# A change to a kernel

A Trainium2 kernel in raw Bass. Each change is traced through the code before it is run; then its result is given, and at the end why.

## The inputs

From the reference program:

~~~python
kernel_name = 'mk_adj_preln_d2_adj_r2_14fe14'
_drawn_inputs = setup_inputs
def setup_inputs(seed: int=0):
    np.random.seed(seed)
    _w = jnp.asarray
    def _rec_inputs():
        import jax
        import jax.numpy as jnp
        _gk = jax.random.key(seed)
        x = 7.22e-05 + 1 * jax.random.normal(jax.random.fold_in(_gk, 1), (8, 2048, 128), jnp.float32)
        _a = jax.random.bernoulli(jax.random.fold_in(_gk, 2), 0.0078125, (2048, 2048))
        _a = jnp.logical_or(_a, jnp.swapaxes(_a, -1, -2))
        _a = jnp.logical_or(_a, jnp.eye(2048, dtype=bool))
        _af = _a.astype(jnp.float32)
        _af = _af * jax.random.uniform(jax.random.fold_in(_gk, 3), (2048, 2048), jnp.float32, 0.05, 0.119748)
        adj = _af
        return (x, adj)
    x, adj = _rec_inputs()
    def _L0_gnn_setup():
        import jax, jax.numpy as jnp
        import numpy as np
        B, N, F_IN, F_OUT = (8, 2048, 128, 128)
        key = jax.random.key(seed)
        k1, k2, k3 = jax.random.split(key, 3)
        H = jax.random.normal(k1, (B, N, F_IN), dtype=jnp.float32)
        W = jax.random.normal(k2, (F_IN, F_OUT), dtype=jnp.float32) * (1.0 / np.sqrt(F_IN))
        A = jax.random.normal(k3, (N, N), dtype=jnp.float32) * (1.414 * np.sqrt(2.0 / (N + N)))
        return {'H': H, 'W': W, 'A': A}
    _L0_gnn_all = _L0_gnn_setup()
    _L0_gnn_in = {k: v for k, v in _L0_gnn_all.items() if k in ('W',)}
    del _L0_gnn_all
    def _L1_gnn_setup():
        import jax, jax.numpy as jnp
        import numpy as np
        B, J, F_IN, F_OUT = (8192, 17, 128, 128)
        key = jax.random.key(seed)
        k1, k2, k3, k4 = jax.random.split(key, 4)
        gain = 1.414
        bound = gain * np.sqrt(6.0 / (F_IN + F_OUT))
        W = jax.random.uniform(k2, (3, F_IN, F_OUT), dtype=jnp.float32, minval=-bound, maxval=bound)
        stdv = 1.0 / np.sqrt(F_OUT)
        bias = jax.random.uniform(k4, (F_OUT,), dtype=jnp.float32, minval=-stdv, maxval=stdv)
        return {'x': jax.random.normal(k1, (B, J, F_IN), dtype=jnp.float32), 'W': W, 'adj': jax.random.uniform(k3, (J, J), dtype=jnp.float32), 'bias': bias}
    _L1_gnn_all = _L1_gnn_setup()
    _L1_gnn_in = {k: v for k, v in _L1_gnn_all.items() if k in ('W', 'bias')}
    del _L1_gnn_all
    return {'x': x, 'adj': adj, 'L0_gnn_W': _L0_gnn_in['W'], 'L1_gnn_W': _L1_gnn_in['W'], 'L1_gnn_bias': _L1_gnn_in['bias']}
def setup_inputs(seed=0):
    import zlib
    import numpy as np
    out = dict(_drawn_inputs(seed))
    spreads = {}
    factors = {}
    for name, (base, spread) in spreads.items():
        noise = np.random.default_rng([zlib.crc32(name.encode()), seed]).standard_normal(out[name].shape)
        drawn = base * np.exp(spread * noise) if base else spread * noise
        out[name] = jnp.asarray(drawn.astype(out[name].dtype))
    for name, factor in factors.items():
        out[name] = (out[name] * factor).astype(out[name].dtype)
    return out
~~~

## The kernel

This version passes the check below. Parts that the changes do not touch are left out, as marked.

~~~python
import numpy as np
from contextlib import ExitStack
import concourse.bass as bass
from concourse import mybir
F32 = mybir.dt.float32
F32R = mybir.dt.float32r
ALU = mybir.AluOpType
ACT = mybir.ActivationFunctionType
AX = mybir.AxisListType
P = 128
B, N, F = 8, 2048, 128
NB = N // P
HB = B // 2
W = HB * F
NQ = 4
Q = N // NQ
EPS = 1e-5
L1 = 2 * NB
LAST = 4 * NB
class Step:
    def __init__(self, i, c):
        self.i, self.c = i, c
    def of(self, mul, add):
        return mul * self.c + add if self.i is None else self.i * (2 * mul) + (mul * self.c + add)
    def pair(self, shift, mul):
        k = mul * ((self.c + shift) // 2)
        return k if self.i is None else self.i * mul + k
def wait(eng, sem, value):
# ... lines 29 to 35 stand in the diff
                body(Step(i, c))
# ... lines 37 to 43 stand in the diff
    single(30, 31, 32, 33)
    loop(34, 46)
    single(46, 47, 48, 49)
    loop(50, 62)
    single(62, 63)
def build(nc, x, adj, w_l0, w_l1, bias, out):
    s_dram = nc.dram_tensor("s_dram", (NB, P, N), F32, kind="Internal").ap()
    at_dram = nc.dram_tensor("at_dram", (NB, P, N + P), F32, kind="Internal").ap()
    t_dram = nc.dram_tensor("t_dram", (L1, P, W), F32, kind="Internal").ap()
    g_dram = nc.dram_tensor("g_dram", (L1, P, 2 * W), F32, kind="Internal").ap()
    xv = x.rearrange("(h b) (n p) f -> h n p b f", b=HB, p=P)
    ov = out.rearrange("(h b) (n p) f -> h n p b f", b=HB, p=P)
    rows_v = adj.rearrange("(n p) m -> n p m", p=P)
    cols_v = adj.rearrange("(j p) (n c) -> n p j c", p=P, c=P)
    ctx = ExitStack()
    with ctx:
        def sb(name, shape, dt=F32, at=ctx):
            return at.enter_context(nc.sbuf_tensor(name, shape, dt))
        def sems(*names):
            return [ctx.enter_context(nc.semaphore(n)) for n in names]
        def many(name, n):
            return [ctx.enter_context(nc.semaphore(f"{name}{k}")) for k in range(n)]
# ... lines 66 to 69 left out
        Xh = sb("Xh", [P, NB, W], F32R)
        with ExitStack() as early:
            hst = sb("hst", [P, NB, W], at=early)
            rowb = sb("rowb", [P, 3, N], at=early)
            colb = sb("colb", [P, 3, N], at=early)
            sring = sb("sring", [P, 4, 4 * P], at=early)
            drow = sb("drow", [P, NB, NQ + 1], at=early)
            n0s = [Norm(f"n{u}", early, 2 * HB) for u in range(3)]
        Xl = sb("Xl", [P, NB, W], F32R)
        Yh = sb("Yh", [P, NB, W], F32R)
        Yl = sb("Yl", [P, NB, W], F32R)
        Lh = sb("Lh", [P, NQ, Q], F32R)
        Ll = sb("Ll", [P, NQ, Q], F32R)
        C = sb("C", [P, NQ, Q])
        with ExitStack() as layer0:
            R = sb("R", [P, NQ, Q], at=layer0)
        lx = sb("lx", [P, P])
        lxh, lxl = sb("lxh", [P, P], F32R), sb("lxl", [P, P], F32R)
        g2 = sb("g2", [P, W])
# ... lines 89 to 95 stand in the diff
        h2 = sb("h2", [P, W])
        x1 = sb("x1", [P, 2, W])
        xe = sb("xe", [P, W])
        xp = sb("xp", [P, W])
        g12 = sb("g12", [P, 2, W])
        W0 = sb("W0", [P, F])
        Wh, Wl = sb("Wh", [P, 3 * F], F32R), sb("Wl", [P, 3 * F], F32R)
        biasb = sb("biasb", [P, F])
        ident = sb("ident", [P, P])
        dmid = sb("dmid", [P, P])
        scal = sb("scal", [P, 4, NB])
        cur_e, cur_g = sb("cur_e", [P, 4]), sb("cur_g", [P, 4])
# ... lines 108 to 111 left out
        ne, npn = Norm("ne"), Norm("np")
        psAcc = ctx.enter_context(nc.psum_tensor("psAcc", [P, 2, W], F32))
        psA = ctx.enter_context(nc.psum_tensor("psA", [P, 2, 4 * P], F32))
        psZ = ctx.enter_context(nc.psum_tensor("psZ", [P, W], F32))
        psW = ctx.enter_context(nc.psum_tensor("psW", [P, W], F32))
        psG = ctx.enter_context(nc.psum_tensor("psG", [P, 2, 512], F32))
        ld_row, ld_col, ld_first = many("ld_row", 3), many("ld_col", 3), many("ld_first", NQ)
        ld_x0 = many("ld_x0_", NB)
        ld_c, ld_r, st_s = many("ld_c", NQ), many("ld_r", NQ), many("st_s", NQ)
        st_at, st_t, ld_t, st_o = many("st_at", 2), many("st_t", 2), many("ld_t", 2), many("st_o", 2)
        ld_w, ld_diag, ld_bias, ld_xe, ld_xp, st_g, ld_g2, ld_lx = sems(
# ... lines 123 to 128 stand in the diff
        rT, S_ok, at_ok, lhi, llo, used = sems("rT", "S_ok", "at_ok", "lhi", "llo", "used")
        mk_c, mk_s, mk_ok = sems("mk_c", "mk_s", "mk_ok")
        prep_hi, prep_lo, gpre_lo = sems("prep_hi", "prep_lo", "gpre_lo")
        t0, t0_ok, w0_ok = sems("t0", "t0_ok", "w0_ok")
        yT, yT_ok, yw_ok = sems("yT", "yT_ok", "yw_ok")
        cur_ok, hsum, z_ok, r1_ok, x1_ok = sems("cur_ok", "hsum", "z_ok", "r1_ok", "x1_ok")
# ... lines 135 to 137 left out
        p_st, p_mv, p_ve, p_rs, p_nm, p_h = sems("p_st", "p_mv", "p_ve", "p_rs", "p_nm", "p_h")
        lxh_ok, lxl_ok, g2h_ok, g2l_ok, slot_hi, slot_lo, acc1, o_ok = sems(
            "lxh_ok", "lxl_ok", "g2h_ok", "g2l_ok", "slot_hi", "slot_lo", "acc1", "o_ok")
        CH0 = [(k, g) for k in reversed(range(NB)) for g in range(k // 4 + 1)]
# ... lines 142 to 145 left out
        FIRST0 = [CH0.index((NB - 1 - i, 0)) for i in range(NB)] + [len(CH0)]
        TILES_WITH = [2, 2, 2, 2, 1, 2, 1, 1, 2, 1, 0, 0, 0, 0, 0, 0]
        TURN_AT = [8, 10, 15, 16, 21, 22, 27, 28, 31, 32, 35, 36, 37, 38, 39, 39]
        SCALE_AT = [12, 13, 19, 20, 25, 26, 31, 32, 35, 36, 39]
# ... lines 150 to 155 stand in the diff
            return [e for e, tiles in enumerate(GROUPS) if node(j) in tiles][0]
        def part(s, q):
            return NQ - 1 - q if s.c == 0 else q
# ... lines 159 to 168 stand in the diff
        def step_wait(eng, sem, value):
            eng.wait_ge(const0, 1)
            wait(eng, sem, value)
        block = ctx.enter_context(nc.Block())
        @block.sync
        def _(sp):
# ... lines 175 to 189 left out
            def load0(i):
                k = NB - 1 - i
                if i >= 3:
                    sp.wait_ge(p0S, FIRST0[i - 2])
                sp.dma_start(rowb[:, i % 3, 0:(k + 1) * P], rows_v[k, :, 0:(k + 1) * P]).then_inc(ld_row[i % 3], 16)
                if k:
                    sp.dma_start(colb[:, i % 3, 0:k * P].rearrange("p (j c) -> p j c", c=P),
                                 cols_v[k, :, 0:k, :]).then_inc(ld_col[i % 3], 16)
# ... lines 198 to 212 stand in the diff
                    if s.c == NB:
                        sp.wait_ge(st_s[q], 16 * NB)
                    sp.dma_start(C[:, q, :], strip(s_dram, s, NB, q)).then_inc(ld_c[q], 16)
                else:
                    if s.c == L1:
                        for p in range(2):
                            sp.wait_ge(st_at[p], 16 * NB // 2)
                    back = L1 if s.c < L1 + NB else L1 + NB
                    sp.dma_start(C[:, q, :], strip(at_dram, s, back, q)).then_inc(ld_c[q], 16)
# ... lines 222 to 236 stand in the diff
                p = c % 2
                nxt = Step(t.i, c + 1)
                if c > L1:
# ... lines 240 to 248 stand in the diff
                    if q == 1 and c >= L1 + 2:
                        load_t(t)
                    if q == 2 and c == 0:
                        sp.dma_start(blocks(xe[:, :]), xv[0, 0]).then_inc(ld_xe, 16)
                    if q == 2 and L1 <= c < LAST - 1:
                        step_wait(sp, lxl_ok, t.of(1, 1 - L1))
# ... lines 255 to 300 left out
        def _(pe):
            mm = nc.tensor.matmul
            pe.wait_ge(ident_ok, 2)
            pe.wait_ge(const0, 2)
            def columns0(e):
                tiles = [m for m in GROUPS[e] if m < NB - 1]
                dst = psW if e < len(GROUPS) - 1 else psAcc[:, 1, :]
                pe.wait_ge(p0C, ADDS0[FIRST0[NB - 1 - tiles[0]]] + 1)
                wait(pe, d_cols, e)
                if e == len(GROUPS) - 1:
                    pe.wait_ge(t0_ok, NB)
                for i, m in enumerate(tiles):
                    last = nc.tensor.transpose(dst[:, i * P:(i + 1) * P], colacc[:, m * P:(m + 1) * P], ident[:, :])
                last.then_inc(p0D, 1)
            def by_W0(dst, src):
                for b in range(HB):
                    f = slice(b * F, (b + 1) * F)
                    last = mm(dst[:, f], src[:, f], W0[:, :], start=True, stop=True)
                return last
            def turn0(j):
                pe.wait_ge(s0_h, j + 1)
# ... lines 322 to 331 stand in the diff
                    done = j - 3 if j >= 14 else j - 1
                    wait(pe, prep_hi, done)
# ... lines 334 to 344 stand in the diff
                if i == 0:
                    pe.wait_ge(ld_first[g], 32)
                elif g == 0:
# ... lines 348 to 353 left out
                for j in range(4 * g, min(4 * g + 4, k + 1)):
                    src = rowb[:, i % 3, j * P:(j + 1) * P] if j == k else colb[:, i % 3, j * P:(j + 1) * P]
                    last = nc.tensor.transpose(psA[:, n % 2, (j - 4 * g) * P:(j - 4 * g + 1) * P], src, ident[:, :])
                last.then_inc(p0T, 1)
                for e in range(len(COLS_AT)):
                    if COLS_AT[e] == n:
                        columns0(e)
                for j in range(NB):
                    if TURN_AT[j] == n:
                        turn0(j)
# ... lines 364 to 387 stand in the diff
                    wait(pe, prep_hi, t.of(1, NB - 1))
                    wait(pe, prep_lo, t.of(1, NB - 1))
                    by_W0(psW[:, :], yTs).then_inc(yw_ok, 1)
                if k == 7 and 2 <= c < L1 + 2:
                    wait(pe, h2_ok, t.of(1, -1))
                    if c <= NB:
                        wait(pe, yT_ok, t.of(1, 0))
# ... lines 395 to 404 stand in the diff
                        wait(pe, hTlo, t.of(1, -1))
                    else:
                        wait(pe, yT_ok, t.of(1, 0))
                    turn(xp, yT)
                if k in (11, 14) and 2 <= c < L1 + 2:
# ... lines 410 to 412 left out
                    for b in ((0, 1) if k == 11 else (2, 3)):
                        f = slice(b * F, (b + 1) * F)
                        wait(pe, gev, t.of(4, -8 + b - 1))
                        mm(psG[:, b % 2, 0:3 * F], hTh[:, f], Wh[:, :], start=True, stop=False)
                        mm(psG[:, b % 2, 0:3 * F], hTh[:, f], Wl[:, :], start=False, stop=False)
                        mm(psG[:, b % 2, 0:3 * F], hTl[:, f], Wh[:, :], start=False, stop=True).then_inc(g_ok, 1)
            def body(t):
# ... lines 420 to 427 stand in the diff
                    wait(pe, o_ok, t.of(1, -1 - L1))
                if c > L1 and c != L1 + NB:
                    wait(pe, slot_hi, t.of(1, -L1))
                    wait(pe, slot_lo, t.of(1, -L1))
                for q in range(NQ):
                    wait(pe, lhi, t.of(4, q + 1))
# ... lines 434 to 453 stand in the diff
                    wait(pe, lxl_ok, t.of(1, 1 - L1))
                    wait(pe, g2h_ok, t.of(1, 1 - L1))
                    wait(pe, g2l_ok, t.of(1, 1 - L1))
# ... lines 457 to 463 stand in the diff
            act.wait_ge(ld_w, 32)
            A(Wh[:, :], x1[:, 0, 0:3 * F], ACT.Copy).then_inc(whi_ok, 1)
            act.wait_ge(const0, 2)
            act.wait_ge(d_zero, 1)
            def normal0(j):
                act.wait_ge(s0_nm, j // 2 + 1)
                n0, o = n0s[j // 2 % 3], HB * (j % 2)
                for b in range(HB):
                    f = slice(b * F, (b + 1) * F)
                    last = A(hst[:, node(j), f], hst[:, node(j), f], ACT.Relu,
                             bias=n0.nm[:, o + b:o + b + 1], scale=n0.rs[:, o + b:o + b + 1])
                last.then_inc(s0_h, 1)
# ... lines 476 to 499 stand in the diff
                if s.c < NB:
                    act.dma_start(strip(s_dram, s, 0, part(s, q)), C[:, q, :]).then_inc(st_s[q], 16)
            for n, (k, g) in enumerate(CH0):
                w = min(4, k + 1 - 4 * g) * P
                act.wait_ge(p0S, n + 1)
                A(sring[:, n % 4, 0:w], sring[:, n % 4, 0:w], ACT.Relu, accum_out=drow[:, k, g:g + 1]).then_inc(p0R, 1)
# ... lines 506 to 510 left out
                        turned0(j)
# ... lines 512 to 530 stand in the diff
                    wait(act, st_g, t.of(16, -32))
                A(g12[:, :, b * F:(b + 1) * F],
                  psG[:, b % 2, F:3 * F].rearrange("p (k f) -> p k f", k=2), ACT.Copy).then_inc(gev, 1)
            def body(t):
# ... lines 535 to 542 stand in the diff
                    A(lxh[:, :], lx[:, :], ACT.Copy).then_inc(lxh_ok, 1)
# ... lines 544 to 550 stand in the diff
                if 1 <= c <= L1:
                    wait(act, z_ok, t.of(1, 0))
                    if c >= 3:
                        wait(act, st_t[pe_], t.pair(-1, 16))
                    elif c == 1:
                        act.wait_ge(wlo_ok, 1)
                    A(x1[:, pe_, :], z[:, :], ACT.Relu, scale=cur_e[:, 2:3]).then_inc(r1_ok, 1)
                if 1 <= c <= NB:
                    wait(act, yw_ok, t.of(1, 0))
                    A(Yh[:, bass.ds(t.of(1, -1), 1), :], psW[:, :].rearrange("p (o w) -> p o w", o=1), ACT.Copy,
                      scale=cur_e[:, 0:1]).then_inc(prep_hi, 1)
                if 2 <= c < L1 + 2:
                    wait(act, hT, t.of(1, -1))
# ... lines 564 to 589 stand in the diff
                if c < LAST - 1:
                    split_hi(nxt, 2)
                if 1 <= c <= L1:
                    wait(act, e_nm, t.of(1, 0))
                    wait(act, hT, t.of(1, -1))
                    for b in range(HB):
                        f = slice(b * F, (b + 1) * F)
                        last = A(h2[:, f], x1[:, pe_, f], ACT.Relu, bias=ne.nm[:, b:b + 1], scale=ne.rs[:, b:b + 1])
                    last.then_inc(h2_ok, 1)
                    if c < L1:
                        wait(act, x1_ok, t.of(1, 0))
                        src = xv[0, bass.ds(t.of(1, 0), 1)] if c < NB else xv[1, bass.ds(t.of(1, -NB), 1)]
                        act.dma_start(blocks(xe[:, :]), src.rearrange("o p b f -> (o p) b f")).then_inc(ld_xe, 16)
                if 2 <= c < L1 + 2:
                    gev_out(t, 2)
# ... lines 605 to 611 stand in the diff
                    act.dma_start(strip(t_dram, t, 2), x1[:, c % 2, :]).then_inc(st_t[c % 2], 16)
                    wait(act, gev, t.of(4, -8 + 4))
                    act.dma_start(strip(g_dram, t, 2), g12[:, :, :].rearrange("p k w -> p (k w)")).then_inc(st_g, 16)
            def prep(t):
                c = t.c
                dst, _ = half_of(c + NB)
                wait(act, ld_xp, t.of(16, 16))
# ... lines 619 to 621 left out
                A(dst[:, bass.ds(off, 1), :], xp[:, :].rearrange("p (o w) -> p o w", o=1), ACT.Copy).then_inc(prep_hi, 1)
            def slot(t):
                dst, _ = half_of(t.c)
                back = L1 if t.c < L1 + NB else L1 + NB
                wait(act, used, t.of(17, 1 - back))
# ... lines 627 to 633 stand in the diff
            def stats(nrm, src, st, mv, ve, seen):
                for b in range(HB):
                    last = V.bn_stats(nrm.st[:, b, :], src[:, b * F:(b + 1) * F])
                last.then_inc(st, 1)
                step_wait(dve, st, seen)
                for b in range(HB):
                    last = V.bn_aggr(nrm.mv[:, b, :], nrm.st[:, b, :])
                last.then_inc(mv, 1)
                wait(dve, mv, seen)
                V.tensor_scalar(nrm.ve[:, :], nrm.mv[:, :, 1], EPS, None, ALU.add).then_inc(ve, 1)
            def neg_mean(nrm, sem):
# ... lines 645 to 653 stand in the diff
                    V.scalar_tensor_tensor(out=Ll[:, q, :], in0=C[:, q, :], scalar=0.0, in1=Lh[:, q, :].bitcast(F32),
                                           op0=ALU.max, op1=ALU.subtract).then_inc(llo, 1)
                else:
                    V.tensor_tensor(Ll[:, q, :], C[:, q, :], Lh[:, q, :].bitcast(F32), ALU.subtract).then_inc(llo, 1)
            V.memset(drow[:, :, :], 0.0).then_inc(d_zero, 1)
            dve.wait_ge(whi_ok, 1)
            V.tensor_tensor(Wl[:, :], x1[:, 0, 0:3 * F], Wh[:, :].bitcast(F32), ALU.subtract).then_inc(wlo_ok, 1)
            dve.wait_ge(d_zero, 1)
            def stats0(j):
# ... lines 663 to 666 left out
                for b in range(HB):
                    last = V.bn_stats(n0.st[:, o + b, :], hst[:, node(j), b * F:(b + 1) * F])
                last.then_inc(s0_st, 1)
                dve.wait_ge(s0_st, j + 1)
                for b in range(HB):
                    last = V.bn_aggr(n0.mv[:, o + b, :], n0.st[:, o + b, :])
# ... lines 673 to 694 left out
            def scaled_lo(j):
                dve.wait_ge(prep_hi, j + 1)
                n = node(j)
                V.scalar_tensor_tensor(out=Xl[:, n, :], in0=product0(j), scalar=scal[:, 0, n:n + 1],
                                       in1=Xh[:, n, :].bitcast(F32), op0=ALU.mult, op1=ALU.subtract).then_inc(prep_lo, 1)
            for n, (k, g) in enumerate(CH0):
                w = min(4, k + 1 - 4 * g) * P
                dve.wait_ge(p0T, n + 1)
# ... lines 703 to 708 stand in the diff
                    if 2 * j + 1 == n:
# ... lines 710 to 715 left out
                        degrees(e)
# ... lines 717 to 737 stand in the diff
            V.tensor_tensor(scal[:, 2, :], dsafe[:, :], scal[:, 0, :], ALU.mult).then_inc(d_sq, 1)
# ... lines 739 to 744 stand in the diff
                return V.tensor_copy(dst[:, :].rearrange("p (k o) -> p k o", o=1), scal[:, :, bass.ds(o, 1)])
            def t_out(t, b):
                f = slice(b * F, (b + 1) * F)
                wait(dve, g_ok, t.of(4, -8 + b + 1))
                V.scalar_tensor_tensor(out=x1[:, t.c % 2, f], in0=psG[:, b % 2, 0:F], scalar=cur_g[:, 3:4],
                                       in1=x1[:, t.c % 2, f], op0=ALU.mult, op1=ALU.add).then_inc(tev, 1)
            def body(t):
                c = t.c
# ... lines 753 to 759 stand in the diff
                    wait(dve, cur_ok, t.of(1, 1))
                if 1 <= c <= L1:
                    wait(dve, hsum, t.of(1, 0))
                    wait(dve, used, t.of(16, 0))
                    V.scalar_tensor_tensor(out=z[:, :], in0=psAcc[:, pe_, :], scalar=cur_e[:, 1:2], in1=z[:, :],
                                           op0=ALU.mult, op1=ALU.add).then_inc(z_ok, 1)
                if c > L1:
                    result(t)
                if 1 <= c < NB:
                    sum_T(t, NQ - 1)
# ... lines 770 to 777 stand in the diff
                    wait(dve, g2h_ok, t.of(1, 1 - L1))
                    wait(dve, slot_lo, t.of(1, -L1))
                    V.tensor_tensor(g2l[:, :], g2[:, :], g2h[:, :].bitcast(F32), ALU.subtract).then_inc(g2l_ok, 1)
                if c < NB - 1:
                    sum_T(nxt, 0)
                if c < NB:
                    wait(dve, p_rs, t.of(1, 1))
# ... lines 785 to 824 left out
            def slot(t):
                _, dst = half_of(t.c)
                back = L1 if t.c < L1 + NB else L1 + NB
                wait(dve, used, t.of(17, 1 - back))
                wait(dve, g2l_ok, t.of(1, 1 - L1))
                V.tensor_copy(dst[:, bass.ds(t.of(1, -back), 1), :],
                              g2l[:, :].bitcast(F32).rearrange("p (o w) -> p o w", o=1)).then_inc(slot_lo, 1)
            def result(t):
                pp = (t.c - 1) % 2
# ... lines 834 to 840 stand in the diff
            G = nc.gpsimd
            G.memset(mhalf[:, :], -0.5).then_inc(const0, 1)
            G.memset(half[:, :], 0.5).then_inc(const0, 1)
            G.memset(ident[:, :], 0.0).then_inc(ident_ok, 1)
            pool.wait_ge(ident_ok, 1)
            G.affine_select(out=ident[:, :], in_=ident[:, :], compare_op=ALU.not_equal, fill=1.0,
                            base=0, pattern=[[-1, P]], channel_multiplier=1).then_inc(ident_ok, 1)
            pool.wait_ge(const0, 2)
            G.memset(colacc[:, :], 0.0).then_inc(p0C, 1)
            def power(out, base, exponent):
                return G.tensor_tensor(out=out, in0=base, in1=exponent, op=ALU.pow)
            def root(e):
                o = slice(GROUPS[e][0], GROUPS[e][-1] + 1)
                pool.wait_ge(d_safe, e + 1)
# ... lines 855 to 860 stand in the diff
                    pool.wait_ge(p0C, added.get(g, 1))
                    G.tensor_tensor(out=colacc[:, 4 * g * P:4 * g * P + w], in0=colacc[:, 4 * g * P:4 * g * P + w],
                                    in1=sring[:, n % 4, 0:w], op=ALU.add).then_inc(p0C, 1)
                    added[g] = ADDS0[n + 1] + 1
                for u in range(NB // 2):
                    if 4 * u + 2 == n:
                        pool.wait_ge(s0_ve, u + 1)
                        power(n0s[u % 3].rs[:, :], n0s[u % 3].ve[:, :], mhalf[:, 0:2 * HB]).then_inc(s0_rs, 1)
                for e in range(len(DEG_AT)):
                    if DEG_AT[e] - 1 == n:
                        root(e)
# ... lines 872 to 896 stand in the diff
                    hi, lo = half_of(c)
                    o = t.of(1, -NB * (c // NB))
                    pool.wait_ge(prep_hi, NB * (c // NB + 1))
                    pool.wait_ge(prep_lo, NB * (c // NB + 1))
                    wait(pool, r1_ok, t.of(1, 0))
                    G.tensor_tensor(out=z[:, :].rearrange("p (o w) -> p o w", o=1), in0=hi[:, bass.ds(o, 1), :].bitcast(F32),
# ... lines 903 to 948 left out
~~~

## The check

Each version is built for the chip and then run in the instruction-level simulator with its race detector on. The run must end, and the outputs must be finite and agree with the reference within bounds. A version can fail by a data race, a semaphore race, a deadlock, NaN or inf, wrong values, a read of memory that it has not written, or a refusal by the build. The simulator fills memory that was never written with NaN and refuses most reads of bytes that still belong to an earlier tile.

## Change 1, to the kernel above

~~~diff
--- before.py
+++ after.py
@@ -29,7 +29,7 @@
     if isinstance(value, int) and value <= 0:
         return
     eng.wait_ge(sem, value)
-def run_steps(eng, body):
+def run_steps(eng, body, first=0):
     def loop(first, last):
         with eng.Fori(0, (last - first) // 2) as i:
             for c in (first, first + 1):
@@ -37,7 +37,7 @@
     def single(*steps):
         for c in steps:
             body(Step(None, c))
-    single(0, 1, 2, 3)
+    single(*range(first, 4))
     loop(4, 14)
     single(14, 15, 16, 17)
     loop(18, 30)
@@ -89,7 +89,7 @@
         g2h, g2l = sb("g2h", [P, W], F32R), sb("g2l", [P, W], F32R)
         sb("pad", [P, NQ * Q - 3 * P - 3 * W])
         AT = sb("AT", [P, 2, N + P])
-        colacc = AT[:, 1, 0:(NB - 1) * P]
+        colacc = AT[:, 0, 0:(NB - 1) * P]
         yTs = sb("yTs", [P, W])
         hTh, hTl = sb("hTh", [P, W], F32R), sb("hTl", [P, W], F32R)
         z = sb("z", [P, W])
@@ -123,6 +123,7 @@
             "ld_w", "ld_diag", "ld_bias", "ld_xe", "ld_xp", "st_g", "ld_g2", "ld_lx")
         const0, ident_ok, whi_ok, wlo_ok, d_zero = sems("const0", "ident_ok", "whi_ok", "wlo_ok", "d_zero")
         p0T, p0S, p0R, p0C, p0D = sems("p0T", "p0S", "p0R", "p0C", "p0D")
+        cap = ctx.enter_context(nc.semaphore("cap"))
         s0_st, s0_mv, s0_ve, s0_rs, s0_nm, s0_h = sems("s0_st", "s0_mv", "s0_ve", "s0_rs", "s0_nm", "s0_h")
         d_cols, d_sum, d_none, d_safe, d_inv, d_sq, d_ok = sems(
             "d_cols", "d_sum", "d_none", "d_safe", "d_inv", "d_sq", "d_ok")
@@ -150,6 +151,8 @@
         GROUPS = [(14, 15), (12, 13), (10, 11), (8, 9), (6, 7), (4, 5), (0, 1, 2, 3)]
         COLS_AT = [9, 16, 22, 28, 32, 36]
         DEG_AT = [9, 17, 23, 29, 33, 37]
+        SPLIT_AT = [15, 28, 37]
+        MAIN_AT = [18, 19, 24, 25, 33, 34, 37, 38]
         def node(j):
             return NB - 1 - j
         def group_of(j):
@@ -159,10 +162,14 @@
         def half_of(c):
             return (Xh, Xl) if (c // NB) % 2 == 0 else (Yh, Yl)
         T0 = [z[:, :], h2[:, :], g12[:, 0, :], g12[:, 1, :]]
+        def turned(j):
+            return psZ[:, :] if j % 2 else psAcc[:, 1, :]
         def product0(j):
             return psZ[:, :] if j == 12 else psW[:, :] if j == 13 else psG[:, j % 2, :]
         def blocks(ap):
             return ap.rearrange("p (b f) -> p b f", f=F)
+        def turned_strip(s):
+            return Step(None, 0) if s.c == NB else s
         def strip(dram, s, back, q=None):
             a = dram[bass.ds(s.of(1, -back), 1)].rearrange("o p m -> (o p) m")
             return a if q is None else a[:, q * Q:(q + 1) * Q]
@@ -198,15 +205,14 @@
                 j = sum(TILES_WITH[0:i])
                 load_tiles(range(j, j + TILES_WITH[i]))
             def load_next(s, q):
-                if s.c < NB:
-                    step_wait(sp, rT, s.of(4, q - 3))
-                    sp.dma_start(R[:, q, :], rows_v[bass.ds(s.of(1, 0), 1)].rearrange("o p m -> (o p) m")
-                                 [:, part(s, q) * Q:(part(s, q) + 1) * Q]).then_inc(ld_r[q], 16)
                 step_wait(sp, llo, s.of(4, q - 3))
+                if s.c <= NB:
+                    sp.dma_start(R[:, q, :], rows_v[bass.ds(turned_strip(s).of(1, 0), 1)].rearrange("o p m -> (o p) m")
+                                 [:, q * Q:(q + 1) * Q]).then_inc(ld_r[q], 16)
                 if 1 <= s.c <= NB:
                     step_wait(sp, st_s[q], s.of(16, 0))
                 if s.c < NB:
-                    j = 4 * part(s, q)
+                    j = 4 * q
                     src = cols_v[bass.ds(s.of(1, 0), 1), :, j:j + 4, :].rearrange("o p j c -> (o p) j c")
                     sp.dma_start(C[:, q, :].rearrange("p (j c) -> p j c", c=P), src).then_inc(ld_c[q], 16)
                 elif s.c < L1:
@@ -222,15 +228,12 @@
             load_first()
             for i in range(1, NB):
                 load0(i)
-                if i == NB - 5:
-                    load_next(Step(None, 0), 0)
-            for q in range(1, NQ):
-                load_next(Step(None, 0), q)
+            load_next(Step(None, 1), 0)
             sp.dma_start(scal[:, 3, :], bass.AP(adj.tensor, 0, [[N + 1, P], [(N + 1) * P, NB]]),
                          allow_slow_non_contiguous=True).then_inc(ld_diag, 16)
             sp.dma_start(biasb[:, :], bias.partition_broadcast(P)).then_inc(ld_bias, 16)
             sp.dma_start(blocks(xp[:, :]), xv[1, 0]).then_inc(ld_xp, 16)
-            for q in range(NQ - 1):
+            for q in range(1, NQ - 1):
                 load_next(Step(None, 1), q)
             def body(t):
                 c = t.c
@@ -240,9 +243,9 @@
                     store_out(t)
                 if c < LAST - 1:
                     load_next(nxt, NQ - 1)
-                if c < NB:
-                    step_wait(sp, mk_ok, t.of(1, 1))
-                    sp.dma_start(strip(at_dram, t, 0), AT[:, p, :]).then_inc(st_at[p], 16)
+                if 1 <= c <= NB:
+                    step_wait(sp, mk_ok, t.of(1, 0))
+                    sp.dma_start(strip(at_dram, turned_strip(t), 0), AT[:, p, :]).then_inc(st_at[p], 16)
                 for q in range(1, NQ):
                     if c < LAST - 2:
                         load_next(Step(t.i, c + 2), q - 1)
@@ -322,10 +325,10 @@
                 wait(pe, t0_ok, j - 1)
                 for b in range(HB):
                     f = slice(b * F, (b + 1) * F)
-                    last = nc.tensor.transpose(psAcc[:, j % 2, f], hst[:, node(j), f], ident[:, :])
+                    last = nc.tensor.transpose(turned(j)[:, f], hst[:, node(j), f], ident[:, :])
                 last.then_inc(t0, 1)
             def times_W0(j):
-                pe.wait_ge(t0_ok, j + 1)
+                pe.wait_ge(t0_ok, NB if j == 12 else j + 1)
                 if j == 13:
                     pe.wait_ge(d_cols, len(GROUPS) - 1)
                 elif j != 12:
@@ -334,11 +337,22 @@
                     wait(pe, prep_lo, done)
                 by_W0(product0(j), T0[j % 4]).then_inc(w0_ok, 1)
             def rows_T(s, q):
-                wait(pe, ld_r[q], s.of(16, 16))
-                wait(pe, at_ok, s.of(4, q - 1))
+                wait(pe, ld_r[q], s.of(16, 0))
+                wait(pe, at_ok, s.of(4, q - 5))
                 for j in range(4):
                     last = nc.tensor.transpose(psA[:, q % 2, j * P:(j + 1) * P], R[:, q, j * P:(j + 1) * P], ident[:, :])
                 last.then_inc(rT, 1)
+            def main0(j):
+                q, jd = j // 4, 3 - j % 4
+                if j % 4 == 0:
+                    pe.wait_ge(lhi, q + 1)
+                    pe.wait_ge(llo, q + 1)
+                pe.wait_ge(prep_hi, j + 1)
+                pe.wait_ge(prep_lo, j + 1)
+                lh, ll = Lh[:, q, jd * P:(jd + 1) * P], Ll[:, q, jd * P:(jd + 1) * P]
+                mm(psAcc[:, 0, :], lh, Xh[:, node(j), :], start=j == 0, stop=False)
+                mm(psAcc[:, 0, :], lh, Xl[:, node(j), :], start=False, stop=False)
+                mm(psAcc[:, 0, :], ll, Xh[:, node(j), :], start=False, stop=j == NB - 1).then_inc(used, 1)
             pe.wait_ge(ld_w, 32)
             for n, (k, g) in enumerate(CH0):
                 i = NB - 1 - k
@@ -364,24 +378,34 @@
                 for j in range(len(SCALE_AT)):
                     if SCALE_AT[j] - 1 == n:
                         times_W0(j)
-            for q in range(2):
-                pe.wait_ge(p0S, len(CH0) - 1 + q)
-                rows_T(Step(None, 0), q)
+                for j in range(len(MAIN_AT)):
+                    if MAIN_AT[j] == n:
+                        main0(j)
+            pe.wait_ge(p0S, len(CH0) - 1)
+            rows_T(Step(None, 1), 0)
             times_W0(11)
+            columns0(len(GROUPS) - 1)
+            pe.wait_ge(p0S, len(CH0))
+            rows_T(Step(None, 1), 1)
             times_W0(12)
-            columns0(len(GROUPS) - 1)
             times_W0(13)
-            rows_T(Step(None, 0), 2)
+            main0(8)
+            main0(9)
             times_W0(14)
-            rows_T(Step(None, 0), 3)
+            main0(10)
             times_W0(15)
+            main0(11)
+            rows_T(Step(None, 1), 2)
+            rows_T(Step(None, 1), 3)
+            for j in range(12, NB):
+                main0(j)
             def turn(src, sem):
                 for b in range(HB):
                     last = nc.tensor.transpose(psZ[:, b * F:(b + 1) * F], src[:, b * F:(b + 1) * F], ident[:, :])
                 last.then_inc(sem, 1)
             def finish(t, k):
                 c = t.c
-                if k == 3 and 1 <= c <= NB:
+                if k == (7 if c == 1 else 3) and 1 <= c <= NB:
                     if c == 1:
                         pe.wait_ge(d_ok, 1)
                     wait(pe, yT_ok, t.of(1, 0))
@@ -395,10 +419,10 @@
                     wait(pe, hThi, t.of(1, -2))
                     wait(pe, hTlo, t.of(1, -2))
                     turn(h2, hT)
+                if k == 0 and c == 1:
+                    pe.wait_ge(p_h, 1)
+                    turn(xp, yT)
                 if k == 11 and c < NB:
-                    if c == 0:
-                        pe.wait_ge(prep_hi, 13)
-                        pe.wait_ge(prep_lo, 13)
                     wait(pe, p_h, t.of(1, 1))
                     if c >= 2:
                         wait(pe, hThi, t.of(1, -1))
@@ -420,8 +444,8 @@
                 c = t.c
                 rh, rl = half_of(c)
                 acc = psAcc[:, c % 2, :]
-                if c < 2:
-                    pe.wait_ge(t0_ok, NB)
+                if c == 1:
+                    pe.wait_ge(d_cols, len(GROUPS))
                 elif c < L1 + 2:
                     wait(pe, z_ok, t.of(1, -1))
                 else:
@@ -434,20 +458,18 @@
                     wait(pe, llo, t.of(4, q + 1))
                     for j in range(4):
                         k = 4 * q + j
-                        jd = 3 - j if c == 0 else j
-                        kd = 4 * part(t, q) + jd
-                        lh, ll = Lh[:, q, jd * P:(jd + 1) * P], Ll[:, q, jd * P:(jd + 1) * P]
+                        lh, ll = Lh[:, q, j * P:(j + 1) * P], Ll[:, q, j * P:(j + 1) * P]
                         if c % NB == 0:
                             pe.wait_ge(prep_hi, c + k + 1)
                             if c < L1:
                                 pe.wait_ge(prep_lo, c + k + 1)
                             else:
                                 pe.wait_ge(gpre_lo, c - L1 + k + 1)
-                        mm(acc, lh, rh[:, kd, :], start=k == 0, stop=False)
-                        mm(acc, lh, rl[:, kd, :], start=False, stop=False)
-                        mm(acc, ll, rh[:, kd, :], start=False, stop=c < L1 and k == NB - 1).then_inc(used, 1)
+                        mm(acc, lh, rh[:, k, :], start=k == 0, stop=False)
+                        mm(acc, lh, rl[:, k, :], start=False, stop=False)
+                        mm(acc, ll, rh[:, k, :], start=False, stop=c < L1 and k == NB - 1).then_inc(used, 1)
                         finish(t, k)
-                    if c < NB - 1:
+                    if c < NB:
                         rows_T(Step(t.i, c + 1), q)
                 if c >= L1:
                     wait(pe, lxh_ok, t.of(1, 1 - L1))
@@ -457,7 +479,7 @@
                     mm(acc, lxh[:, :], g2h[:, :], start=False, stop=False)
                     mm(acc, lxh[:, :], g2l[:, :], start=False, stop=False)
                     mm(acc, lxl[:, :], g2h[:, :], start=False, stop=True).then_inc(acc1, 1)
-            run_steps(pe, body)
+            run_steps(pe, body, 1)
         @block.scalar
         def _(act):
             A = nc.scalar.activation
@@ -476,24 +498,26 @@
             def turned0(j):
                 act.wait_ge(t0, j + 1)
                 wait(act, w0_ok, j - 3)
-                A(T0[j % 4], psAcc[:, j % 2, :], ACT.Copy).then_inc(t0_ok, 1)
+                A(T0[j % 4], turned(j), ACT.Copy).then_inc(t0_ok, 1)
             def scaled_hi(j):
                 act.wait_ge(d_inv, group_of(j) + 1)
                 act.wait_ge(w0_ok, j + 1)
                 n = node(j)
                 A(Xh[:, n, :], product0(j), ACT.Copy, scale=scal[:, 0, n:n + 1]).then_inc(prep_hi, 1)
             def copy_T(s, q):
-                wait(act, rT, s.of(4, q + 1))
+                wait(act, rT, s.of(4, q - 3))
                 if q == 0:
-                    wait(act, st_at[s.c % 2], s.pair(0, 16))
-                    if s.c == 1:
+                    wait(act, st_at[s.c % 2], s.pair(-1, 16))
+                    if s.c == 2:
                         act.wait_ge(p0D, len(GROUPS))
-                A(AT[:, s.c % 2, part(s, q) * Q:(part(s, q) + 1) * Q], psA[:, q % 2, :], ACT.Copy).then_inc(at_ok, 1)
+                A(AT[:, s.c % 2, q * Q:(q + 1) * Q], psA[:, q % 2, :], ACT.Copy).then_inc(at_ok, 1)
             def split_hi(s, q):
-                if s.c < NB:
-                    wait(act, S_ok, s.of(4, q + 1))
+                if s.c == 0:
+                    act.wait_ge(cap, 4 * (q + 1))
+                elif s.c < NB:
+                    wait(act, S_ok, s.of(4, q - 3))
                 else:
-                    wait(act, ld_c[q], s.of(16, 16))
+                    wait(act, ld_c[q], s.of(16, 0))
                 if s.c:
                     wait(act, used, s.of(16, -16 + 4 * q + 4))
                 A(Lh[:, q, :], C[:, q, :], ACT.Relu if s.c < L1 else ACT.Copy).then_inc(lhi, 1)
@@ -512,19 +536,35 @@
                 for j in range(len(SCALE_AT)):
                     if SCALE_AT[j] == n:
                         scaled_hi(j)
-            copy_T(Step(None, 0), 0)
+                for q in range(NQ - 1):
+                    if SPLIT_AT[q] == n:
+                        split_hi(Step(None, 0), q)
+            def normal_xp(t):
+                wait(act, p_nm, t.of(1, 1))
+                for b in range(HB):
+                    f = slice(b * F, (b + 1) * F)
+                    last = A(xp[:, f], xp[:, f], ACT.Relu, bias=npn.nm[:, b:b + 1], scale=npn.rs[:, b:b + 1])
+                last.then_inc(p_h, 1)
+            def turned_xp(t):
+                wait(act, yT, t.of(1, 1))
+                wait(act, yw_ok, t.of(1, 0))
+                if t.c < NB - 1:
+                    act.dma_start(blocks(xp[:, :]), xv[1, bass.ds(t.of(1, 1), 1)]
+                                  .rearrange("o p b f -> (o p) b f")).then_inc(ld_xp, 16)
+                A(yTs[:, :], psZ[:, :], ACT.Copy).then_inc(yT_ok, 1)
+            copy_T(Step(None, 1), 0)
             scaled_hi(11)
-            copy_T(Step(None, 0), 1)
-            split_hi(Step(None, 0), 0)
-            scaled_hi(12)
-            scaled_hi(13)
-            split_hi(Step(None, 0), 1)
-            copy_T(Step(None, 0), 2)
-            scaled_hi(14)
-            copy_T(Step(None, 0), 3)
-            scaled_hi(15)
-            split_hi(Step(None, 0), 2)
             split_hi(Step(None, 0), 3)
+            copy_T(Step(None, 1), 1)
+            for j in range(12, NB):
+                scaled_hi(j)
+            split_hi(Step(None, 1), 0)
+            normal_xp(Step(None, 0))
+            split_hi(Step(None, 1), 1)
+            copy_T(Step(None, 1), 2)
+            turned_xp(Step(None, 0))
+            split_hi(Step(None, 1), 2)
+            copy_T(Step(None, 1), 3)
             def gev_out(t, b):
                 wait(act, tev, t.of(4, -8 + b + 1))
                 if b == 0:
@@ -535,8 +575,7 @@
                 c = t.c
                 pe_ = (c - 1) % 2
                 nxt = Step(t.i, c + 1)
-                if c:
-                    split_hi(t, NQ - 1)
+                split_hi(t, NQ - 1)
                 if c >= L1:
                     wait(act, ld_lx, t.of(16, 16 * (1 - L1)))
                     wait(act, acc1, t.of(1, -L1))
@@ -544,7 +583,7 @@
                     wait(act, ld_g2, t.of(16, 16 * (1 - L1)))
                     wait(act, slot_hi, t.of(1, -L1))
                     A(g2h[:, :], g2[:, :], ACT.Copy).then_inc(g2h_ok, 1)
-                if c < NB - 1:
+                if c < NB:
                     copy_T(nxt, 0)
                 if c < LAST - 1:
                     split_hi(nxt, 0)
@@ -564,26 +603,17 @@
                     wait(act, g_ok, t.of(4, -8))
                     A(hTh[:, :], psZ[:, :], ACT.Copy).then_inc(hThi, 1)
                 if c < NB:
-                    wait(act, p_nm, t.of(1, 1))
-                    for b in range(HB):
-                        f = slice(b * F, (b + 1) * F)
-                        last = A(xp[:, f], xp[:, f], ACT.Relu, bias=npn.nm[:, b:b + 1], scale=npn.rs[:, b:b + 1])
-                    last.then_inc(p_h, 1)
+                    normal_xp(t)
                 elif c < L1 + NB:
                     prep(t)
-                if c < NB - 1:
+                if c < NB:
                     copy_T(nxt, 1)
                 if c < LAST - 1:
                     split_hi(nxt, 1)
-                if c < NB - 1:
+                if c < NB:
                     copy_T(nxt, 2)
                 if c < NB:
-                    wait(act, yT, t.of(1, 1))
-                    wait(act, yw_ok, t.of(1, 0))
-                    if c < NB - 1:
-                        act.dma_start(blocks(xp[:, :]), xv[1, bass.ds(t.of(1, 1), 1)]
-                                      .rearrange("o p b f -> (o p) b f")).then_inc(ld_xp, 16)
-                    A(yTs[:, :], psZ[:, :], ACT.Copy).then_inc(yT_ok, 1)
+                    turned_xp(t)
                 if 2 <= c < L1 + 2:
                     gev_out(t, 0)
                     gev_out(t, 1)
@@ -605,7 +635,7 @@
                     gev_out(t, 3)
                 if c >= L1:
                     slot(t)
-                if c < NB - 1:
+                if c < NB:
                     copy_T(nxt, 3)
                 if 2 <= c < L1 + 2:
                     wait(act, tev, t.of(4, -8 + 4))
@@ -627,7 +657,7 @@
                 wait(act, g2h_ok, t.of(1, 1 - L1))
                 A(dst[:, bass.ds(t.of(1, -back), 1), :], g2h[:, :].bitcast(F32).rearrange("p (o w) -> p o w", o=1),
                   ACT.Copy).then_inc(slot_hi, 1)
-            run_steps(act, body)
+            run_steps(act, body, 1)
         @block.vector
         def _(dve):
             V = nc.vector
@@ -645,9 +675,9 @@
                 V.scalar_tensor_tensor(out=nrm.nm[:, :], in0=nrm.mv[:, :, 0], scalar=-1.0, in1=nrm.rs[:, :],
                                        op0=ALU.mult, op1=ALU.mult).then_inc(sem, 1)
             def sum_T(s, q):
-                wait(dve, at_ok, s.of(4, q + 1))
-                wait(dve, ld_c[q], s.of(16, 16))
-                V.tensor_tensor(C[:, q, :], AT[:, s.c % 2, part(s, q) * Q:(part(s, q) + 1) * Q], C[:, q, :], ALU.add).then_inc(S_ok, 1)
+                wait(dve, at_ok, s.of(4, q - 3))
+                wait(dve, ld_c[q], s.of(16, 0))
+                V.tensor_tensor(C[:, q, :], AT[:, s.c % 2, q * Q:(q + 1) * Q], C[:, q, :], ALU.add).then_inc(S_ok, 1)
             def split_lo(s, q):
                 wait(dve, lhi, s.of(4, q + 1))
                 if s.c < L1:
@@ -703,6 +733,7 @@
                 if n >= 4:
                     dve.wait_ge(p0R, n - 3)
                     wait(dve, p0C, ADDS0[n - 3] + 1)
+                    wait(dve, cap, sum(1 for m in range(n - 3) if CH0[m][1] == 0))
                 V.tensor_tensor(sring[:, n % 4, 0:w], psA[:, n % 2, 0:w],
                                 rowb[:, (NB - 1 - k) % 3, 4 * g * P:4 * g * P + w], ALU.add).then_inc(p0S, 1)
                 for j in range(NB):
@@ -717,21 +748,25 @@
                 for j in range(len(SCALE_AT)):
                     if SCALE_AT[j] + 2 == n:
                         scaled_lo(j)
-            sum_T(Step(None, 0), 0)
+                for q in range(NQ - 1):
+                    if SPLIT_AT[q] + 2 == n:
+                        split_lo(Step(None, 0), q)
             degrees(len(GROUPS) - 1)
             scaled_lo(10)
             scaled_lo(11)
-            sum_T(Step(None, 0), 1)
-            split_lo(Step(None, 0), 0)
+            sum_T(Step(None, 1), 0)
+            split_lo(Step(None, 0), 3)
+            dve.wait_ge(ld_xp, 16)
+            stats(npn, xp, p_st, p_mv, p_ve, 1)
             scaled_lo(12)
             scaled_lo(13)
-            sum_T(Step(None, 0), 2)
-            split_lo(Step(None, 0), 1)
             scaled_lo(14)
-            sum_T(Step(None, 0), 3)
+            dve.wait_ge(p_rs, 1)
+            neg_mean(npn, p_nm)
             scaled_lo(15)
-            split_lo(Step(None, 0), 2)
-            split_lo(Step(None, 0), 3)
+            split_lo(Step(None, 1), 0)
+            sum_T(Step(None, 1), 1)
+            split_lo(Step(None, 1), 1)
             dve.wait_ge(d_inv, len(GROUPS))
             V.scalar_tensor_tensor(out=scal[:, 1, :], in0=scal[:, 0, :], scalar=-0.5, in1=scal[:, 0, :],
                                    op0=ALU.mult, op1=ALU.mult).then_inc(d_ok, 1)
@@ -739,6 +774,8 @@
             dve.wait_ge(ld_diag, 16)
             dve.wait_ge(d_sq, 1)
             dve.wait_ge(d_ok, 1)
+            sum_T(Step(None, 1), 2)
+            split_lo(Step(None, 1), 2)
             def pick(dst, t, shift):
                 back = shift + NB * ((t.c - shift) // NB)
                 o = t.of(1, -back)
@@ -753,7 +790,7 @@
                 pe_ = (c - 1) % 2
                 nxt = Step(t.i, c + 1)
                 if c < L1 + 2:
-                    picks = ([(cur_g, 2)] if c >= 2 else []) + ([(cur_e, 1 if c else 0)] if c <= L1 else [])
+                    picks = ([(cur_g, 2)] if c >= 2 else []) + ([(cur_e, 1)] if c <= L1 else [])
                     for dst, shift in picks:
                         last = pick(dst, t, shift)
                     last.then_inc(cur_ok, 1)
@@ -770,8 +807,7 @@
                 if c < NB:
                     wait(dve, ld_xp, t.of(16, 16))
                     stats(npn, xp, p_st, p_mv, p_ve, t.of(1, 1))
-                if c:
-                    split_lo(t, NQ - 1)
+                split_lo(t, NQ - 1)
                 if c >= L1:
                     wait(dve, lxh_ok, t.of(1, 1 - L1))
                     V.tensor_tensor(lxl[:, :], lx[:, :], lxh[:, :].bitcast(F32), ALU.subtract).then_inc(lxl_ok, 1)
@@ -834,7 +870,8 @@
                 wait(dve, acc1, t.of(1, -L1))
                 wait(dve, ld_t[pp], t.pair(-1 - L1, 16) + 16)
                 V.tensor_tensor(x1[:, pp, :], psAcc[:, pp, :], x1[:, pp, :], ALU.add).then_inc(o_ok, 1)
-            run_steps(dve, body)
+            pick(cur_e, Step(None, 0), 0).then_inc(cur_ok, 1)
+            run_steps(dve, body, 1)
             result(Step(None, LAST))
         @block.gpsimd
         def _(pool):
@@ -855,6 +892,9 @@
                 power(scal[:, 0, o], dsafe[:, o], mhalf[:, 0:len(GROUPS[e])]).then_inc(d_inv, 1)
             added = {}
             for n, (k, g) in enumerate(CH0):
+                if g == 0:
+                    pool.wait_ge(p0R, n + 1)
+                    G.tensor_copy(C[:, NQ - 1 - k // 4, (k % 4) * P:(k % 4 + 1) * P], sring[:, n % 4, 0:P]).then_inc(cap, 1)
                 if BELOW0[n]:
                     w = BELOW0[n] * P
                     pool.wait_ge(p0R, n + 1)
@@ -872,25 +912,29 @@
             root(len(GROUPS) - 1)
             def masks(s):
                 p = s.c % 2
-                wait(pool, S_ok, s.of(4, 4))
+                if s.c < NB:
+                    wait(pool, S_ok, s.of(4, 0))
+                else:
+                    pool.wait_ge(at_ok, 4 * NB)
+                o = turned_strip(s).of(1, 0)
                 at = AT[:, p, :].rearrange("p (j c) -> p j c", c=P)
-                if not isinstance(s.of(1, 0), int) or s.c:
-                    step_wait(pool, mk_ok, s.of(1, 0))
-                G.tensor_copy(dmid[:, :].rearrange("p (o c) -> p o c", o=1), at[:, bass.ds(s.of(1, 0), 1), :]).then_inc(mk_c, 1)
-                wait(pool, mk_c, s.of(1, 1))
+                step_wait(pool, mk_ok, s.of(1, -1))
+                G.tensor_copy(dmid[:, :].rearrange("p (o c) -> p o c", o=1), at[:, bass.ds(o, 1), :]).then_inc(mk_c, 1)
+                wait(pool, mk_c, s.of(1, 0))
                 G.tensor_tensor(out=tiny[:, :], in0=half[:, 0:1], in1=half[:, 0:1], op=ALU.add)
                 G.affine_select(out=AT[:, p, N:N + P], in_=dmid[:, :], compare_op=ALU.is_gt, fill=0.0,
                                 base=0, pattern=[[1, P]], channel_multiplier=-1)
                 G.affine_select(out=dmid[:, :], in_=dmid[:, :], compare_op=ALU.is_gt, fill=0.0,
                                 base=0, pattern=[[-1, P]], channel_multiplier=1).then_inc(mk_s, 1)
-                step_wait(pool, mk_s, s.of(1, 1))
-                G.tensor_copy(at[:, bass.ds(s.of(1, 0), 1), :], dmid[:, :].rearrange("p (o c) -> p o c", o=1)).then_inc(mk_ok, 1)
+                step_wait(pool, mk_s, s.of(1, 0))
+                G.tensor_copy(at[:, bass.ds(o, 1), :], dmid[:, :].rearrange("p (o c) -> p o c", o=1)).then_inc(mk_ok, 1)
             pool.wait_ge(ld_bias, 16)
             def body(t):
                 c = t.c
                 pe_ = (c - 1) % 2
+                if 1 <= c <= NB:
+                    masks(t)
                 if c < NB:
-                    masks(t)
                     wait(pool, p_ve, t.of(1, 1))
                     power(npn.rs[:, :], npn.ve[:, :], mhalf[:, 0:HB]).then_inc(p_rs, 1)
                 if c < L1:
~~~

### Trace

1. Hunks in order.
- `run_steps` gets `first`.
- `colacc` moves from `AT[:, 1]` to `AT[:, 0]`.
- New semaphore `cap`, new `SPLIT_AT` and `MAIN_AT`, new `turned(j)` (psZ or psAcc bank 1) and `turned_strip`.
- SP: R loads cover strips 1..16 (16 meaning row 0), gated by `llo`; C loads start at strip 1; `at_dram` stores run c=1..16.
- PE: `turn0`, `times_W0(12)`, `rows_T` counts, new `main0` into psAcc bank 0, tail reordered, body starts at 1.
- ACT: counts shift by one strip; `split_hi` of strip 0 waits on `cap`; `normal_xp` and `turned_xp` are hoisted.
- DVE: `sring` reuse waits on `cap`; tail reordered; an extra `pick` of `cur_e`.
- Pool: copies `sring` into C; `masks` runs for c=1..16.

2. Does the capture put the right blocks in C? CH0 chunk (k,0) holds S[k,0] in `sring[:, n % 4, 0:P]`. It goes to slot `3 - k//4`, column `k%4`. `main0(j)` uses node k=15-j, q=j//4=3-k//4, jd=3-j%4=k%4, so they match. The store keeps `part(s, q)`=3-q, so block k lands at column k*P of `s_dram`. The captured data has already had Relu, and later uses apply Relu too. Closed.

3. Is `cap` counted right? Chunks with g=0 sit at n=0,4,8,12,16,19,22,25,28,30,32,34,36,37,38,39. `cap`>=4 is met at n=12 and `split_hi` q=0 is at 15; 8 at n=25 against 28; 12 at n=34 against 37; 16 in the tail. DVE before reusing slot n%4 waits for the g=0 chunks with m<=n-4, which is the last holder. The pool copy waits `p0R >= n + 1`, so the Relu is done. `root` is at pool iteration DEG_AT-1, waiting on DVE iteration DEG_AT; DVE then needs copies only to DEG_AT-4. No cycle.

4. Does early memory overlap C, Lh or R? In bytes from the start of `early`: hst 0-32K, rowb to 56K, colb to 80K, sring to 88K, then drow and norms. Xl, Yh, Yl take 0-96K. Lh, Ll, C and R start at 96K or later, past sring and drow; the norms are a few small tiles. The capture and early splits touch nothing live.

5. `main0` in the loop: `main0(0)` at PE n=18 needs `lhi`>=1 (ACT n=15), `llo`>=1 (DVE n=17), `prep_hi`/`prep_lo`>=1 (12, 14). j=2 at 24 needs 19/21. j=4 at 33 needs split 28/30 and scale 25/27. j=7 at 38 needs 32/34. Each wait points to an earlier chunk iteration, so PE has already supplied the transposes. Closed.

6. PSUM banks. Before the body, psAcc bank 0 is now only for `main0`, `start` only at j=0, so no other first matmul clears its written bits there; the Trainium skill on PSUM makes that clear cover the whole bank. Even turns use bank 1, odd use psZ; `wait(pe, t0_ok, j - 1)` covers the turn two back. `times_W0(12)` writes psZ after `t0_ok`>=16. `columns0(6)` writes bank 1 after `t0_ok`>=16, and body 1 waits `d_cols`>=7.

7. Tail cycle? PE: `rows_T(1,0)` needs `p0S`>=39 and `ld_r[0]`>=16; SP issues that after `llo`>=1. Then `times_W0(11)` gives w0_ok 12, which ACT `turned0(15)` wants, before `columns0(6)`. `rows_T(1,1)` needs p0S 40. `times_W0(14)` needs prep 11, `times_W0(15)` prep 12: both in the DVE lines before `sum_T(1,0)`. `rows_T(1,3)` needs `ld_r[3]`, hence `llo`>=4, hence DVE `split_lo(0,3)` and ACT `split_hi(0,3)`, hence cap 16; and `at_ok`>=2 by `copy_T(1,1)`. Each supplier comes before any wait on this PE instruction.

8. ACT `turned_xp(0)` waits `yT`>=1, produced by PE at c=1, k=0. PE gets there with `lhi`>=5 and `llo`>=5; ACT `split_hi(1,0)` precedes and DVE `split_lo(1,0)` follows it. `p_h`>=1 comes from `normal_xp(0)`, needing `p_nm`, needing `p_rs` from pool body 0. The removed psZ waits on prep 13 are met by `main0(12)`. At k=7, PE waits `yT_ok`>=1; its k=4 needs `lhi`,`llo`>=6, supplied before `turned_xp`. `rows_T(2,0)` needs `at_ok`>=3, and `copy_T(1,2)` precedes `turned_xp`. `rows_T(2,1)` needs 4, from `copy_T(1,3)`, after the k=7 work. No cycle.

9. Body 1: DVE waits `hsum`>=1 (pool body 0, not blocked by masks) and `used`>=16 (all `main0`). It then does `sum_T(1,3)`, giving S_ok 4, which frees `masks(1)`, then `p_rs` 2. ACT `split_hi(1,3)` waits S_ok 4 and `used` 16. Closed.

10. Is R overwritten too soon? Its load waits `llo`>=4s+q-3, that is `split_lo(s-1,q)`, which follows S_ok, at_ok and rT of that quarter. For s=1 R has no earlier reader. C loads also wait `st_s[q]`>=16s. `ld_c` and `ld_r` counts start at strip 1, matching `s.of(16, 0)`. `used` for Lh still advances 16 a strip.

11. AT slots. `copy_T(3,0)` waits `pair(-1,16)`=16 on st_at[1], the store of strip 1; s=4 waits 16 on st_at[0], strip 2; s=16 waits 112, the seven stores 2..14. colacc in slot 0 is held until `p0D`>=7 at s=2. Strip 16: at_ok reaches 64, `masks` uses block 0, mk_ok reaches 16, SP stores it to strip 0. Each parity then has 8 stores, the 128 that the L1 loads want. In loop 4..13, c+2<=15, so `turned_strip` meets 16 only in single steps 14 to 16.

12. Extra `pick`: `pick(cur_e, Step(None, 0), 0)` and the first pick in body 1 both write `cur_e` from column 0 (t.of(1,-1)=0), with no wait between. Could that be a race? Both are DVE copies of identical values on a strict FIFO engine; nothing reads between them, and the `cur_ok`>=2 wait follows both. The Trainium skill warns of same-engine reads after writes, which this is not. It does not say how the detector treats two writes, so a small doubt stays. `scal` rows are covered by ld_diag, d_sq, d_ok.

13. Forecast: no broken count, cycle or overlap was found. The riskiest new access is the pool read of `sring` into C, closed by `wait(dve, cap, ...)` on reuse and `act.wait_ge(cap, 4 * (q + 1))` on use. The version should pass; the remaining risks are the left-out lines and the two adjacent `cur_e` writes.

Verdict before the run: it passes the check (chance of passing: 77 in 100).

### Result

The version failed with a data race.

~~~text
RaceCondition: Single-core race (core 0)
WRITE(cur_e) without proper synchronization with prior op WRITE(cur_e) which is DVE instruction #253, but this WRITE is only synchronized with DVE instructions through #251.
Prior Instruction I-6434 : DVE TensorCopy out=[dt.float32@cur_e_set:[[4, 128], [1, 4]]] in=[dt.float32@scal_set:[[64, 128], [16, 4]]]  update:S[cur_ok]++1
Current Instruction I-6435 : DVE TensorCopy out=[dt.float32@cur_e_set:[[4, 128], [1, 4]]] in=[dt.float32@scal_set:[[64, 128], [16, 4]]]  update:S[cur_ok]++1
~~~

## Why change 1 failed

Another version passed the same check. Against the failing version:

~~~diff
--- before.py
+++ after.py
@@ -204,11 +204,13 @@
                                  cols_v[k, :, 0:k, :]).then_inc(ld_col[i % 3], 16)
                 j = sum(TILES_WITH[0:i])
                 load_tiles(range(j, j + TILES_WITH[i]))
+            def load_rows(s, q):
+                sp.dma_start(R[:, q, :], rows_v[bass.ds(turned_strip(s).of(1, 0), 1)].rearrange("o p m -> (o p) m")
+                             [:, q * Q:(q + 1) * Q]).then_inc(ld_r[q], 16)
             def load_next(s, q):
                 step_wait(sp, llo, s.of(4, q - 3))
-                if s.c <= NB:
-                    sp.dma_start(R[:, q, :], rows_v[bass.ds(turned_strip(s).of(1, 0), 1)].rearrange("o p m -> (o p) m")
-                                 [:, q * Q:(q + 1) * Q]).then_inc(ld_r[q], 16)
+                if 2 <= s.c <= NB:
+                    load_rows(s, q)
                 if 1 <= s.c <= NB:
                     step_wait(sp, st_s[q], s.of(16, 0))
                 if s.c < NB:
@@ -228,6 +230,8 @@
             load_first()
             for i in range(1, NB):
                 load0(i)
+            for q in range(NQ):
+                load_rows(Step(None, 1), q)
             load_next(Step(None, 1), 0)
             sp.dma_start(scal[:, 3, :], bass.AP(adj.tensor, 0, [[N + 1, P], [(N + 1) * P, NB]]),
                          allow_slow_non_contiguous=True).then_inc(ld_diag, 16)
@@ -871,6 +875,7 @@
                 wait(dve, ld_t[pp], t.pair(-1 - L1, 16) + 16)
                 V.tensor_tensor(x1[:, pp, :], psAcc[:, pp, :], x1[:, pp, :], ALU.add).then_inc(o_ok, 1)
             pick(cur_e, Step(None, 0), 0).then_inc(cur_ok, 1)
+            dve.wait_ge(cur_ok, 1)
             run_steps(dve, body, 1)
             result(Step(None, LAST))
         @block.gpsimd
~~~

Before the step loop the failing version issues `pick(cur_e, Step(None, 0), 0).then_inc(cur_ok, 1)`, then `run_steps(dve, body, 1)`. Body 1 starts with `picks`, whose `(cur_e, 1)` entry issues a second `tensor_copy` into all of `cur_e`. The body's own `wait(dve, cur_ok, t.of(1, 1))` comes after that copy. The two copies are neighbours, I-6434 and I-6435, each with `update:S[cur_ok]++1`. The second is ordered only through DVE #251, and the first is #253.

The deciding rule comes from the message: two DVE writes of the same bytes need a wait or an explicit drain between them; queue order does not count.

In the original kernel body 0 made the first pick, and its `wait(dve, cur_ok, t.of(1, 1))`, value 1, stood before body 1's pick. Starting at step 1 removed that wait.

Hunk 3, `dve.wait_ge(cur_ok, 1)`, restores the order and truly cures what the message reports.

A chip should not be harmed. Both picks read column 0 of `scal` (offset 0, then `t.of(1, -1)` = 0), nothing printed writes `scal` between them, and the bytes stored are equal in either order. The Trainium skill page on VectorE warns of stale reads after writes, which this pair is not. No chip run was made.

On a chip. Only the checker objects to this; by the code and the pages no harm to the result on a chip follows (not run).

The trace in hindsight. Step 12 found the exact pair and argued it away, leaving only "a small doubt". It wrote "both write `cur_e` from column 0 (t.of(1,-1)=0), with no wait between", then relied on "identical values on a strict FIFO engine". Equal values and FIFO issue answer whether the chip is harmed, not whether the race detector accepts unordered writes.

The printed code showed the discipline: `dve.wait_ge(d_zero, 1)` after the `drow` memset, and on Pool `step_wait(pool, mk_ok, s.of(1, -1))` before `dmid` is rewritten. It also showed that body 0's `wait(dve, cur_ok, t.of(1, 1))` had vanished with the skipped step. The later `cur_ok`>=2 wait that step 12 cites protects readers of the second copy, but cannot order that copy after the first.

Step 13 therefore ranked the risks wrongly: it named the `sring` capture as riskiest and the two `cur_e` writes only among the remaining risks. The recounts of `cap`, the AT stores and the tail waits in steps 3, 7 and 11 hold.

To carry over. When a loop's first step is peeled off and replaced by a few hoisted instructions, list the same-engine waits that the dropped step held, and check that each hoisted write is waited on before the next step rewrites the same buffer, even with equal values.
